# A change to a kernel

A Trainium2 kernel in raw Bass. Each change is traced through the code before it is run; then its result is given, and at the end why.

## The inputs

From the reference program:

~~~python
kernel_name = 'mk_xattn_seq_d4_seqx_r8_5ddb6a'
~~~

The reference program's inputs, by name, type and shape:

~~~text
x: float32 [16, 128, 256]
ctx_2048: float32 [16, 128, 256]
mask_BxS2_ik0: int32 [16, 128]
mask_1x1xSxS2_fc1: float32 [1, 1, 128, 128]
mask_Bx1xSxS2_ff1: float32 [16, 1, 128, 128]
L0_xattn_Wq: float32 [128, 128]
L0_xattn_Wk: float32 [128, 128]
L0_xattn_Wv: float32 [128, 128]
L0_xattn_Wo: float32 [128, 128]
L0_xattn_ln_q_g: float32 [128]
L0_xattn_ln_q_b: float32 [128]
L0_xattn_ln_kv_g: float32 [128]
L0_xattn_ln_kv_b: float32 [128]
L0_xattn_ffn_ln_g: float32 [128]
L0_xattn_ffn_ln_b: float32 [128]
L0_xattn_W1: float32 [128, 256]
L0_xattn_b1: float32 [256]
L0_xattn_W2: float32 [256, 128]
L0_xattn_b2: float32 [128]
L1_xattn_q_w: float32 [256, 256]
L1_xattn_q_b: float32 [256]
L1_xattn_kv_w: float32 [256, 512]
L1_xattn_kv_b: float32 [512]
L1_xattn_out_w: float32 [256, 256]
L1_xattn_out_b: float32 [256]
L1_xattn_postnorm_w: float32 [256]
L1_xattn_mlp_w1: float32 [256, 1024]
L1_xattn_mlp_b1: float32 [1024]
L1_xattn_mlp_w2: float32 [1024, 256]
L1_xattn_mlp_b2: float32 [256]
L2_xattn_ln1_scale: float32 [256]
L2_xattn_ln1_offset: float32 [256]
L2_xattn_wq1: float32 [256, 2048]
L2_xattn_bq1: float32 [2048]
L2_xattn_wk1: float32 [256, 2048]
L2_xattn_bk1: float32 [2048]
L2_xattn_wv1: float32 [256, 2048]
L2_xattn_bv1: float32 [2048]
L2_xattn_wo1: float32 [2048, 256]
L2_xattn_bo1: float32 [256]
L2_xattn_bias_k1: float32 [1, 1, 16, 128]
L2_xattn_bias_v1: float32 [1, 1, 16, 128]
L2_xattn_ln2_scale: float32 [256]
L2_xattn_ln2_offset: float32 [256]
L2_xattn_wq2: float32 [256, 2048]
L2_xattn_bq2: float32 [2048]
L2_xattn_wk2: float32 [256, 2048]
L2_xattn_bk2: float32 [2048]
L2_xattn_wv2: float32 [256, 2048]
L2_xattn_bv2: float32 [2048]
L2_xattn_wo2: float32 [2048, 256]
L2_xattn_bo2: float32 [256]
L2_xattn_bias_k2: float32 [1, 1, 16, 128]
L2_xattn_bias_v2: float32 [1, 1, 16, 128]
L2_xattn_ln_mlp_scale: float32 [256]
L2_xattn_ln_mlp_offset: float32 [256]
L2_xattn_w_fc1: float32 [256, 1024]
L2_xattn_b_fc1: float32 [1024]
L2_xattn_w_fc2: float32 [1024, 256]
L2_xattn_b_fc2: float32 [256]
L3_xattn_ln1_s: float32 [256]
L3_xattn_ln1_b: float32 [256]
L3_xattn_w_qkv: float32 [256, 768]
L3_xattn_b_qkv: float32 [768]
L3_xattn_w_ao: float32 [256, 256]
L3_xattn_b_ao: float32 [256]
L3_xattn_ln2_s: float32 [256]
L3_xattn_ln2_b: float32 [256]
L3_xattn_w_q: float32 [256, 256]
L3_xattn_b_q: float32 [256]
L3_xattn_w_kv: float32 [256, 512]
L3_xattn_b_kv: float32 [512]
L3_xattn_w_co: float32 [256, 256]
L3_xattn_b_co: float32 [256]
L3_xattn_ln3_s: float32 [256]
L3_xattn_ln3_b: float32 [256]
L3_xattn_w1: float32 [256, 1024]
L3_xattn_b1: float32 [1024]
L3_xattn_w2: float32 [1024, 256]
L3_xattn_b2: float32 [256]
~~~

## The kernel

This version passes the check below. Parts that the changes do not touch are left out, as marked.

~~~python
from contextlib import ExitStack
import numpy as np
import concourse.bass as bass
from concourse import mybir
F32 = mybir.dt.float32
F32R = mybir.dt.float32r
BF16 = mybir.dt.bfloat16
I32 = mybir.dt.int32
ALU = mybir.AluOpType
ACT = mybir.ActivationFunctionType
AX = mybir.AxisListType.X
P = 128
B = 16
D = 256
S = 128
H = 16
BANK = 512
SLOT = 32
# ... lines 19 to 40 left out
        self.ap, self.full, self.free, self.jobs = ap, full, free, jobs
# ... lines 42 to 81 left out
def load_constants(c):
    nc = c.nc
    loaded, made, shapes_loaded = (c.lasting(n) for n in ("constants_loaded", "constants_made", "shapes_loaded"))
    with nc.Block() as block:
# ... lines 86 to 97 left out
        def _(pool):
            pool.memset(c.ident[:, :], 0.0).then_inc(made, 1)
            pool.memset(c.ident_bf[:, :], 0.0).then_inc(made, 1)
            pool.memset(c.ones_bf[:, :], 1.0).then_inc(made, 1)
            pool.memset(c.minus_half[:, :], -0.5).then_inc(made, 1)
            pool.memset(c.epsilons[:, 0:1], 1e-5).then_inc(made, 1)
            pool.memset(c.epsilons[:, 1:2], 1e-6).then_inc(made, 1)
            pool.memset(c.quarter[:, :], 0.25).then_inc(made, 1)
            pool.memset(c.one[:, :], 1.0).then_inc(made, 1)
            pool.wait_ge(made, 8)
            for m in (c.ident, c.ident_bf):
# ... lines 109 to 115 stand in the diff
        sync.dma_start(c.w[name][:, :, :], c.dram[name]).then_inc(loaded, 16)
def inverse_root(pool, c, chain, at, value, out, eps, n):
    small = c.epsilons[:, 0 if eps == 1e-5 else 1:1 if eps == 1e-5 else 2].unsqueeze(1).to_broadcast([P, n, 1])
    pool.tensor_tensor(out=out, in0=value, in1=small, op=ALU.add).then_inc(chain, 1)
    pool.wait_ge(chain, at + 1)
    return pool.tensor_tensor(out=out, in0=out, in1=c.minus_half[:, 0:n].unsqueeze(2), op=ALU.pow)
def product(pe, out, left, right, start, stop):
    for n, (a, b) in enumerate(((0, 0), (1, 0), (0, 1))):
        last = pe.matmul(out, left[a], right[b], start=(start and n == 0), stop=(stop and n == 2))
# ... lines 125 to 127 left out
def carry_wait(act, c):
    c.carried = (c.carried + 1) % 8
    act.activation(c.waiter_act[:, c.carried:c.carried + 1], c.minus_half[:, 0:1], ACT.Copy)
def carry_wait_pool(pool, c):
    c.carried = (c.carried + 1) % 8
    pool.tensor_tensor(out=c.waiter_pool[:, c.carried:c.carried + 1], in0=c.one[:, :], in1=c.one[:, :], op=ALU.mult)
def norm_transposed(c, name, gamma, beta):
    nc = c.nc
    with ExitStack() as ctx:
        def sb(n, shape, dt=F32):
            return ctx.enter_context(nc.sbuf_tensor(f"{name}_{n}", shape, dt))
        sems = []
        def sem(n):
            sems.append(ctx.enter_context(nc.semaphore(f"{name}_{n}")))
            return sems[-1]
        stats = sb("stats", [P, 2, 6])
        mean_var = sb("mean_var", [P, 2, 2])
        rstd = sb("rstd", [P, 2, 1])
        xn = sb("xn", [P, 2, D])
        psum = [ctx.enter_context(nc.psum_tensor(f"{name}_psum{i}", [P, BANK], F32)) for i in range(2)]
        turned = [Bank(psum[i], sem(f"turned_full{i}"), sem(f"turned_free{i}"), 1) for i in range(2)]
        stats_done = sem("stats_done")
        var_done = sem("var_done")
        rstd_done = sem("rstd_done")
        pool_chain = sem("pool_chain")
        xn_done = sem("xn_done")
        ctx.callback(clear_semaphores, nc, sems)
        block = ctx.enter_context(nc.Block())
        def turn(s):
            return s.i + s.k // 2 + 1
# ... lines 158 to 220 left out
        def sb(n, shape, dt=F32):
            return ctx.enter_context(nc.sbuf_tensor(f"{name}_{n}", shape, dt))
        sems = []
        def sem(n):
            sems.append(ctx.enter_context(nc.semaphore(f"{name}_{n}")))
            return sems[-1]
# ... lines 227 to 348 left out
        self.scale = scale
# ... lines 350 to 380 left out
        def sb(n, shape, dt=F32):
            return ctx.enter_context(nc.sbuf_tensor(f"{z.name}_{n}", shape, dt))
        sems = []
        def sem(n):
            sems.append(ctx.enter_context(nc.semaphore(f"{z.name}_{n}")))
            return sems[-1]
        QK = sb("QK", [P, 2, z.ct * (z.nq + z.nk)])
        QT = [QK[:, p, 0:z.ct * z.nq].rearrange("p (t q) -> p t q", t=z.ct) for p in range(2)]
        KT = [QK[:, p, z.ct * z.nq:].rearrange("p (t k) -> p t k", t=z.ct) for p in range(2)]
# ... lines 390 to 398 left out
        V = sb("V", [P, 2, z.kt, H, SLOT])
        neg_max_T = sb("neg_max_T", [P, 2, z.nq], BF16)
        width = z.ct * P
        neg_max = sb("neg_max", [P, z.qt, H])
        neg_max_bf = sb("neg_max_bf", [P, z.qt, P], BF16)
        PT = sb("PT", [P, 3, BANK])
        ctx_den = sb("ctx_den", [P, 4, z.nq])
        rden = sb("rden", [P, z.qt, H, 1])
        ctx_q = sb("ctx_q", [P, z.qt, H, z.dh])
# ... lines 408 to 422 left out
            stats = sb("stats", [P, 4, 6])
            mean_var = sb("mean_var", [P, 4, 2])
            rstd = sb("rstd", [P, 4, 1])
            xn = sb("xn", [P, 4, P])
# ... lines 427 to 435 left out
            mask_in = sb("mask_in", [P, 2, 2, S])
            mask_mul = sb("mask_mul", [P, 2, 2, S])
            mask_add = sb("mask_add", [P, 2, 2, S])
# ... lines 439 to 444 left out
        banks = [ctx.enter_context(nc.psum_tensor(f"{z.name}_psum{i}", [P, BANK], F32)) for i in range(8)]
# ... lines 446 to 448 left out
        front = group(0, "front", 2, z.early_jobs + z.score_jobs + 1)
        turned = group(2, "turned", 2, z.turned_jobs)
# ... lines 451 to 460 left out
        set_up = sem("set_up")
        x_loaded = [sem(f"x_loaded{p}") for p in range(2)]
        mask_loaded = [sem(f"mask_loaded{p}") for p in range(2)]
        mask_made = sem("mask_made")
# ... lines 465 to 467 left out
        stats_done = sem("stats_done")
        var_done = sem("var_done")
        rstd_done = sem("rstd_done")
        rstd_part = sem("rstd_part")
        xn_done = sem("xn_done")
        scaled = sem("scaled")
# ... lines 474 to 479 left out
        max_done = sem("max_done")
        probs_ready = sem("probs_ready")
        rden_done = sem("rden_done")
# ... lines 483 to 657 left out
            def score(b, j):
                if masked:
                    bk, k = F(z.early_jobs + j)
                    pool.wait_ge(bk.free, bk.nth(b.n, k) + 1)
                    p = b.k % 2 if cross else 0
                    pool.tensor_tensor(out=by_head(s_biased[:, j % 2, :]), in0=by_head(s_masked[:, j % 2, :]),
                                       in1=all_heads(mask_add[:, p, 0, :]), op=ALU.add).then_inc(s_ready, 1)
# ... lines 665 to 771 left out
            def turn(b, _):
                bk, k = F(N_JOB)
                pe.wait_ge(max_done, b.times(3, 3))
                pe.wait_ge(bk.free, bk.nth(b.n, k))
                for q in range(z.qt):
                    last = pe.transpose(bk.ap[:, :].bitcast(BF16)[:, q * P:(q + 1) * P], neg_max_bf[:, q, :],
                                        c.ident_bf[:, :])
                last.then_inc(bk.full, 1)
# ... lines 780 to 1009 left out
            def maximum(b, j, src):
                per_tile = H // z.hk
                q, h = j // per_tile, j % per_tile * z.hk
                return dve.tensor_reduce(neg_max[:, q, h:h + z.hk], src.rearrange("p (h k) -> p h k", h=z.hk), AX,
                                         ALU.max, negate=True)
# ... lines 1015 to 1042 left out
            def turn(b, _):
                bk, k = F(N_JOB)
                dve.wait_ge(bk.full, bk.nth(b.n, k))
                dve.tensor_copy(neg_max_T[:, b.k % 2, :], bk.ap[:, :].bitcast(BF16)[:, 0:z.nq]).then_inc(bk.free, 1)
# ... lines 1047 to 1122 left out
        self.steps = steps
    def place(self, *stages):
        return {step: n for n, step in enumerate(step for step in self.steps if step[0] in stages)}
    def run(self, stages):
        for stage, *at in self.steps:
            if stage in stages:
                stages[stage](*at)
# ... lines 1130 to 1140 left out
    steps = []
# ... lines 1142 to 1163 left out
def attention2(c):
    nc = c.nc
    order = order2()
    scale = float(P) ** -0.5
    W = S + 1
    with ExitStack() as ctx:
        def sb(n, shape, dt=F32):
            return ctx.enter_context(nc.sbuf_tensor(f"l2_{n}", shape, dt))
        sems = []
        def sem(n):
            sems.append(ctx.enter_context(nc.semaphore(f"l2_{n}")))
            return sems[-1]
# ... lines 1176 to 1183 left out
        stats = sb("stats", [P, 4, 6])
        mean_var = sb("mean_var", [P, 4, 2])
        rstd = sb("rstd", [P, 4, 1])
        xn = sb("xn", [P, 4, D])
        n_full = sb("n_full", [P, 2, BANK])
        QT = sb("QT", [P, BANK])
        KT = sb("KT", [P, 4, W])
        V = c.values
        neg_max = sb("neg_max", [P, 4])
        probs = sb("probs", [P, 4, W])
        den = sb("den", [P, 4])
        rden = sb("rden", [P, 4])
        PT = sb("PT", [P, BANK])
        context = [sb(f"context_{n}", [P, BANK], F32R) for n in ("high", "low")]
# ... lines 1198 to 1205 left out
        set_up = sem("set_up")
# ... lines 1207 to 1210 left out
        stats_done, var_done = sem("stats_done"), sem("var_done")
        rstd_part, rstd_done = sem("rstd_part"), sem("rstd_done")
        xn_done, x_biased, n_ready = sem("xn_done"), sem("x_biased"), sem("n_ready")
# ... lines 1214 to 1216 left out
        s_full, max_done, exp_done = sem("s_full"), sem("max_done"), sem("exp_done")
        rden_done, probs_ready = sem("rden_done"), sem("probs_ready")
# ... lines 1219 to 1231 left out
        def batches(g):
            return slice(4 * g, 4 * g + 4)
# ... lines 1234 to 1301 left out
            def stats_root(n):
                pool.wait_ge(var_done, n + 1)
                inverse_root(pool, c, rstd_part, n, mean_var[:, :, 1:2], rstd[:, :, :], 1e-5, 4).then_inc(rstd_done, 1)
# ... lines 1305 to 1357 left out
            def turn(s):
                n = turn_at["turn", s]
                pe.wait_ge(probs_ready, s + 1)
                if n:
                    pe.wait_ge(t_free, n)
                for i in range(4):
                    last = pe.transpose(t_bank[:, i * S:(i + 1) * S], probs[:, i, 0:S], c.ident[:, :])
                last.then_inc(t_full, 1)
# ... lines 1366 to 1388 left out
            def normed(n, t):
                at = turn_at["normed", n, t]
                pe.wait_ge(xn_done, n + 1)
                if at:
                    pe.wait_ge(t_free, at)
                for i in range(4):
                    last = pe.transpose(t_bank[:, i * S:(i + 1) * S], xn[:, i, t * P:(t + 1) * P], c.ident[:, :])
                last.then_inc(t_full, 1)
# ... lines 1397 to 1440 left out
        def _(dve):
# ... lines 1442 to 1462 left out
            def turn(s):
                dve.wait_ge(t_full, turn_at["turn", s] + 1)
                if s:
                    dve.wait_ge(c_full, s)
                dve.tensor_copy(PT[:, :], t_bank[:, :]).then_inc(t_free, 1)
# ... lines 1468 to 1476 left out
            def value(u, i):
                dve.wait_ge(v_full, value_at["value", u, i] + 1)
                if u >= 2:
                    dve.wait_ge(c_full, 4 * (u - 2) + 4)
                dve.tensor_tensor(out=V[:, u % 2, i, :], in0=v_bank[:, :], in1=value_rows[:, u // 4 % 2, 0, :],
                                  op=ALU.add).then_inc(v_free, 1)
            def add(s, half):
# ... lines 1484 to 1488 left out
                dve.tensor_tensor(out=x, in0=x, in1=o_bank[:, :], op=ALU.add).then_inc(o_free, 1)
            def share(s):
                dve.wait_ge(exp_done, s + 1)
                dve.reciprocal(rden[:, :], den[:, :]).then_inc(rden_done, 1)
                dve.wait_ge(rden_done, s + 1)
# ... lines 1494 to 1499 left out
class Ring:
    def __init__(self, banks, full, free, place):
        self.banks, self.full, self.free, self.place = banks, full, free, place
    def __call__(self, *job):
        n = self.place[job]
# ... lines 1505 to 1514 stand in the diff
        def quad(stage, s):
            if 0 <= s < 4 * UNITS3:
                steps.append((stage, s // 4, s % 4))
        def projection(stage, ahead, t):
            n = (p + ahead) // 4
# ... lines 1520 to 1557 stand in the diff
        sems = []
        def sem(n):
            sems.append(ctx.enter_context(nc.semaphore(f"l3_{n}")))
            return sems[-1]
        mask_in = sb("mask_in", [P, 3, S])
        mask_mul = sb("mask_mul", [P, 3, S])
        mask_add = sb("mask_add", [P, 3, S])
        ctx_in = sb("ctx_in", [P, 2, 2, 4, S])
        stats = sb("stats", [P, 4, 6])
# ... lines 1567 to 1594 stand in the diff
        ctx_loaded = [sem(f"ctx_loaded{i}") for i in range(2)]
# ... lines 1596 to 1602 stand in the diff
        def is_cross(u):
# ... lines 1604 to 1620 stand in the diff
                src = c.dram["cross_mask"][u - B, 0] if is_cross(u) else c.dram["self_mask"][0]
                sync.dma_start(mask_in[:, mask_slot(u), :], src).then_inc(mask_loaded[mask_slot(u)], 16)
# ... lines 1623 to 1626 left out
            load_mask(0)
            for g in range(2):
# ... lines 1629 to 1687 stand in the diff
            def source(u):
                g = u // 4 % 4
                return ctx_in[:, g % 2, :, :, :] if is_cross(u) else c.nT[:, :, 4 * g:4 * g + 4, :]
            def source_ready(u):
                g = u // 4 % 4
# ... lines 1693 to 1768 stand in the diff
                last.then_inc(full, 1)
            order.run({"normed": normed, "query": query, "key": key, "value": value, "score": score, "turn": turn,
# ... lines 1771 to 1908 stand in the diff
    with ExitStack() as ctx:
        def sb(n, shape, dt=F32):
            return ctx.enter_context(nc.sbuf_tensor(n, shape, dt))
        c.x_flat = sb("x", [P, B * D])
        c.x = c.x_flat[:, :].rearrange("p (b d) -> p b d", b=B)
        c.cols = sb("cols", [P, N_COLS])
        c.rows = sb("rows", [P, N_ROWS])
        c.ident = sb("ident", [P, P])
# ... lines 1917 to 1921 left out
        c.one = sb("one", [P, 1])
        c.waiter = sb("waiter", [P, 1])
# ... lines 1924 to 1930 stand in the diff
        def col(name, t):
            at, n = COL_AT[name]
            return c.cols[:, at + t:at + t + 1]
        def row(name):
            return c.rows[:, ROW_AT[name]:ROW_AT[name] + ROW_LEN[name]]
        def pair(name):
            return c.rows[:, ROW_AT[name]:ROW_AT[name] + 2 * S].rearrange("p (s c) -> p s c", s=2).unsqueeze(2)\
# ... lines 1938 to 1944 stand in the diff
        c.l2_loaded = c.lasting("l2_loaded")
# ... lines 1946 to 1959 left out
        def tokens_T(scope, name, side="left"):
            return scope.enter_context(nc.sbuf_tensor(name, [P, 2 * B * S], F32, side=side))
        def by_batch(flat):
            return flat[:, :].rearrange("p (t b s) -> p t b s", t=2, b=B)
        with ExitStack() as mid:
            with ExitStack() as two:
                with ExitStack() as early:
# ... lines 1967 to 1970 left out
                    with ExitStack() as first:
                        c.acc_flat = tokens_T(first, "acc")
                        with nc.sbuf_tensor("pos", [P, 4, P], F32) as pos:
# ... lines 1974 to 1984 left out
                c.values = mid.enter_context(nc.sbuf_tensor("values", [P, 2, 4, BANK], F32))
# ... lines 1986 to 2017 left out
def laid_out(i):
# ... lines 2019 to 2068 left out
    rows = {
# ... lines 2070 to 2073 left out
        "l3_ao_b": g["L3_xattn_b_ao"], "l3_co_b": g["L3_xattn_b_co"], "l3_b2": g["L3_xattn_b2"],
    }
    a["rows"] = np.concatenate([rows[name] for name in ROWS])
    pe = positions().reshape(2, P, P).transpose(1, 0, 2)
# ... lines 2078 to 2084 stand in the diff
    import concourse.bacc as bacc
    from concourse.bass_utils import run_bass_kernel_spmd
# ... lines 2087 to 2094 left out
~~~

## The check

Each version is built for the chip and then run in the instruction-level simulator with its race detector on. The run must end, and the outputs must be finite and agree with the reference within bounds. A version can fail by a data race, a semaphore race, a deadlock, NaN or inf, wrong values, a read of memory that it has not written, or a refusal by the build. The simulator fills memory that was never written with NaN and refuses most reads of bytes that still belong to an earlier tile.

## Change 1, to the kernel above

~~~diff
--- before.py
+++ after.py
@@ -109,7 +109,7 @@
                 pool.affine_select(out=m[:, :], in_=m[:, :], compare_op=ALU.not_equal, fill=1.0, base=0,
                                    pattern=[[-1, P]], channel_multiplier=1).then_inc(made, 1)
             pool.wait_ge(shapes_loaded, 16)
-            pool.tensor_copy(c.select[:, :], c.shapes[:, 2 * H:]).then_inc(made, 1)
+            pool.tensor_copy(c.select[:, :], c.shapes[:, 2 * H:3 * H + 4]).then_inc(made, 1)
             pool.wait_ge(made, 11)
 def load_weights(sync, c, names, loaded):
     for name in names:
@@ -1505,10 +1505,10 @@
         i = n % len(self.banks)
         return self.banks[i], self.full[i], self.free[i], n // len(self.banks)
 UNITS3 = 2 * B
+SCORES3 = 6
 def order3():
-    stats_at = {n: 4 * n - 7 if n < 8 else 4 * n - 10 for n in range(12)}
     steps = []
-    for p in range(-7, UNITS3 + 8):
+    for p in range(-8, UNITS3 + 8):
         def unit(stage, behind, *rest):
             if 0 <= p - behind < UNITS3:
                 steps.append((stage, p - behind, *rest))
@@ -1520,38 +1520,59 @@
             if (p + ahead) % 4 == 0 and 0 <= n < 8:
                 steps.append((stage, n, t))
         def norm(stage, behind, *rest):
-            steps.extend((stage, n, *rest) for n, at in stats_at.items() if at == p - behind)
+            for n in range(12):
+                if p - behind == (4 * n - 7 if n < 8 else 4 * n - 9):
+                    steps.append((stage, n, *rest))
         for k in range(4):
             s = 4 * p + k
-            quad("score", s)
-            quad("turn", s - 2)
-            quad("bias", s)
             if k == 0:
-                unit("out", 2)
-                unit("blocks", -1, 0)
+                unit("context", 2)
+            if k == 1:
+                unit("context_T", 3)
+            if k == 2:
+                unit("untangle", 2)
+            if k < 3:
+                quad("product", s)
+                quad("mask", s)
+            quad("maximum", s - 1)
+            if k == 2:
+                quad("product", s + 1)
+                quad("mask", s + 1)
+            if k == 0:
                 projection("query", 4, 0)
                 projection("key", 3, 0)
                 norm("normed", 2, 0)
             if k == 1:
-                unit("context", 1)
                 projection("query", 4, 1)
                 projection("key", 3, 1)
                 norm("normed", 2, 1)
             if k == 2:
-                unit("value", -1)
-                unit("untangle", 1)
-                unit("blocks", -1, 1)
-                norm("scaled", 1)
-                norm("stats", 0)
+                unit("value", 0)
             if k == 3:
-                unit("share", 1)
-                unit("context_T", 1)
-            quad("probs", s)
+                unit("score", -1)
+            quad("turn", s - 3)
+            quad("exponents", s - 1)
+            quad("turned", s - 3)
+            if k == 0:
+                unit("added", 4)
+                unit("slots", 2)
+            if k == 1:
+                unit("reciprocal", 1)
+                unit("turned_T", 3)
+            if k == 3:
+                unit("share", 2)
+                unit("values", 0)
+                unit("out", 3)
+                unit("mask_of", -1)
+            norm("stats", 0, k)
+            norm("scaled", 1, k)
+            norm("biased", 2, k)
+            if k == 0:
+                norm("root", 1)
     return Order(steps)
 def attention3(c):
     nc = c.nc
     order = order3()
-    QUADS = 4 * UNITS3
     with ExitStack() as ctx:
         def sb(n, shape, dt=F32):
             return ctx.enter_context(nc.sbuf_tensor(f"l3_{n}", shape, dt))
@@ -1567,28 +1588,22 @@
         mean_var = sb("mean_var", [P, 4, 2])
         rstd = sb("rstd", [P, 4, 1])
         xn = sb("xn", [P, 4, D])
-        QT = sb("QT", [P, 2, 2, BANK])
+        q_bias = sb("q_bias", [P, 2, 2, 2])
+        QT = sb("QT", [P, 2, 2, 2, BANK])
         KT = sb("KT", [P, 2, 2, BANK])
-        blocks = sb("blocks", [P, 3, 8, S])
         V = sb("V", [P, 2, H, SLOT])
-        product_of = sb("product", [P, 2, 4, S])
-        probs = sb("probs", [P, 3, 4, S])
-        neg_max = sb("neg_max", [P, 3, 4])
+        probs = sb("probs", [P, SCORES3, 4, S])
+        neg_max = sb("neg_max", [P, SCORES3, 4])
         den = sb("den", [P, 2, H])
-        rden = sb("rden", [P, H, 1])
-        PT = sb("PT", [P, 4, BANK])
+        rden = sb("rden", [P, 2, H])
+        PT = sb("PT", [P, 2, 4, BANK])
         slots = sb("slots", [P, BANK])
-        ctx_q = sb("ctx_q", [P, H, 16])
+        ctx_q = sb("ctx_q", [P, D])
         ctx_T = sb("ctx_T", [P, 2, S])
         banks = [ctx.enter_context(nc.psum_tensor(f"l3_psum{i}", [P, BANK], F32)) for i in range(8)]
-        def ring(at, n, what, *stages):
-            return Ring(banks[at:at + n], [sem(f"{what}{i}_full") for i in range(n)],
-                        [sem(f"{what}{i}_free") for i in range(n)], order.place(*stages))
-        front = ring(0, 2, "front", "normed", "query", "key", "value")
-        score_ring = ring(2, 2, "score", "score")
-        turn_ring = ring(4, 2, "turn", "turn")
-        context_ring = ring(6, 1, "context", "context")
-        back = ring(7, 1, "back", "untangle", "context_T", "out")
+        score_banks = banks[0:4]
+        work = Ring(banks[4:8], [sem(f"work{i}_full") for i in range(4)], [sem(f"work{i}_free") for i in range(4)],
+                    order.place("context", "context_T", "untangle", "query", "key", "normed", "value", "turn", "out"))
         set_up = sem("set_up")
         mask_loaded = [sem(f"mask_loaded{i}") for i in range(3)]
         mask_made = sem("mask_made")
@@ -1596,7 +1611,8 @@
         stats_done, var_done = sem("stats_done"), sem("var_done")
         rstd_part, rstd_done = sem("rstd_part"), sem("rstd_done")
         xn_done, x_biased = sem("xn_done"), sem("x_biased")
-        blocks_done, max_done, exp_done = sem("blocks_done"), sem("max_done"), sem("exp_done")
+        score_full, product_done = sem("score_full"), sem("product_done")
+        mask_added, max_done, exp_done = sem("mask_added"), sem("max_done"), sem("exp_done")
         rden_done = sem("rden_done")
         ctx.callback(clear_semaphores, nc, sems)
         block = ctx.enter_context(nc.Block())
@@ -1604,17 +1620,18 @@
             return u >= B
         def mask_slot(u):
             return u % 2 if is_cross(u) else 2
-        def block_at(u, j):
-            n = 2 * u + j // 2
-            return n, n % 3
+        def masks_of(u):
+            return u - B + 1 if is_cross(u) else 0
         def batches(n):
             return slice(4 * (n % 4), 4 * (n % 4) + 4)
-        def filled(eng, ring_, *job):
-            _, full, _, k = ring_(*job)
+        def filled(eng, *job):
+            _, full, _, k = work(*job)
             eng.wait_ge(full, k + 1)
-        def emptied(eng, ring_, *job):
-            _, _, free, k = ring_(*job)
+        def emptied(eng, *job):
+            _, _, free, k = work(*job)
             eng.wait_ge(free, k + 1)
+        def four(ap):
+            return ap.unsqueeze(1).to_broadcast([P, 4, S])
         @block.sync
         def _(sync):
             def load_mask(u):
@@ -1629,59 +1646,62 @@
                 load_ctx(g)
             for u in range(B, B + 2):
                 load_mask(u)
-            def value(u):
+            def values(u):
                 if is_cross(u) and u % 4 == 3 and u // 4 < 6:
-                    filled(sync, front, "value", u)
+                    filled(sync, "value", u)
                     load_ctx(u // 4 - 2)
-            def bias(u, j):
-                if is_cross(u) and j == 3 and u + 2 < UNITS3:
-                    sync.wait_ge(mask_made, u - B + 2)
+            def mask_of(u):
+                if is_cross(u) and u + 2 < UNITS3:
+                    sync.wait_ge(mask_made, masks_of(u) + 1)
                     load_mask(u + 2)
-            order.run({"value": value, "bias": bias})
+            order.run({"values": values, "mask_of": mask_of})
         @block.gpsimd
         def _(pool):
             pool.memset(V[:, :, :, :], 0.0).then_inc(set_up, 1)
+            for a in range(2):
+                for t in range(2):
+                    pool.tensor_tensor(out=q_bias[:, a, t, :], in0=c.halves(16),
+                                       in1=c.col(f"l3_q_b{a + 1}", t).to_broadcast([P, 2]), op=ALU.mult)\
+                        .then_inc(set_up, 1)
             def make_mask(u):
-                i = mask_slot(u)
-                n = u - B if is_cross(u) else 0
+                i, n = mask_slot(u), max(u - B, 0)
                 pool.wait_ge(mask_loaded[i], 16 * (n // 2 + 1))
-                if is_cross(u) and n >= 2:
-                    pool.wait_ge(max_done, 4 * (u - 2) + 4)
-                pool.tensor_scalar(out=mask_mul[:, i, :], in0=mask_in[:, i, :], scalar1=-0.25, scalar2=None,
-                                   op0=ALU.mult)
-                pool.tensor_scalar(out=mask_add[:, i, :], in0=mask_in[:, i, :], scalar1=-10000.0, scalar2=10000.0,
+                if n >= 2:
+                    pool.wait_ge(product_done, 4 * (u - 2) + 4)
+                    pool.wait_ge(mask_added, 4 * (u - 2) + 4)
+                pool.tensor_scalar(out=mask_mul[:, i, :], in0=mask_in[:, i, :], scalar1=0.25, scalar2=None, op0=ALU.mult)
+                pool.tensor_scalar(out=mask_add[:, i, :], in0=mask_in[:, i, :], scalar1=10000.0, scalar2=-10000.0,
                                    op0=ALU.mult, op1=ALU.add).then_inc(mask_made, 1)
-            make_mask(0)
-            def stats_root(n):
-                pool.wait_ge(var_done, n + 1)
+            def mask_of(u):
+                if u == 0 or is_cross(u):
+                    make_mask(u)
+            def root(n):
+                pool.wait_ge(var_done, 4 * n + 4)
+                if n:
+                    pool.wait_ge(xn_done, 4 * n)
                 inverse_root(pool, c, rstd_part, n, mean_var[:, :, 1:2], rstd[:, :, :], 1e-5, 4).then_inc(rstd_done, 1)
-            def normed(n, t):
-                if n < 8 and t == 0:
-                    pool.wait_ge(xn_done, n + 1)
-                    x = c.x[:, batches(n), :]
-                    bias = c.row("l3_co_b" if n >= 4 else "l3_ao_b").unsqueeze(1).to_broadcast([P, 4, D])
-                    pool.tensor_tensor(out=x, in0=x, in1=bias, op=ALU.add).then_inc(x_biased, 1)
-            def make_blocks(u, t):
-                n, i = block_at(u, 2 * t)
-                g, at = u // 4, u % 4 * S
-                emptied(pool, front, "query", g, t)
-                if n >= 3:
-                    filled(pool, score_ring, "score", (n - 3) // 2, 1 + 2 * ((n - 3) % 2))
-                pool.tensor_tensor(out=blocks[:, i, :, :],
-                                   in0=QT[:, g % 2, t, at:at + S].unsqueeze(1).to_broadcast([P, 8, S]),
-                                   in1=c.head_mask(16)[:, 8 * t:8 * t + 8].unsqueeze(2).to_broadcast([P, 8, S]),
-                                   op=ALU.mult).then_inc(blocks_done, 1)
-                if t == 1 and is_cross(u + 1) and u + 1 < UNITS3:
-                    make_mask(u + 1)
-            order.run({"stats": stats_root, "normed": normed, "blocks": make_blocks})
+            def biased(n, i):
+                if n < 8:
+                    pool.wait_ge(xn_done, 4 * n + i + 1)
+                    x = c.x[:, n % 4 * 4 + i, :]
+                    pool.tensor_tensor(out=x, in0=x, in1=c.row("l3_co_b" if n >= 4 else "l3_ao_b"), op=ALU.add)\
+                        .then_inc(x_biased, 1)
+            def mask(u, r):
+                s = 4 * u + r
+                if r == 0:
+                    pool.wait_ge(mask_made, masks_of(u) + 1)
+                pool.wait_ge(product_done, s + 1)
+                pool.tensor_tensor(out=probs[:, s % SCORES3, :, :], in0=probs[:, s % SCORES3, :, :],
+                                   in1=four(mask_add[:, mask_slot(u), :]), op=ALU.add).then_inc(mask_added, 1)
+            order.run({"mask_of": mask_of, "root": root, "biased": biased, "mask": mask})
         @block.tensor
         def _(pe):
-            pe.wait_ge(set_up, 1)
+            pe.wait_ge(set_up, 5)
             pe.wait_ge(c.l3_loaded, 16 * len(WEIGHTS_3))
             def weight(u, which):
                 return c.w[f"l3_w{which}" + ("c" if is_cross(u) else "")]
-            def claim(ring_, *job):
-                bank, full, free, k = ring_(*job)
+            def claim(*job):
+                bank, full, free, k = work(*job)
                 if k:
                     pe.wait_ge(free, k)
                 return bank, full
@@ -1693,76 +1713,84 @@
                 if is_cross(u):
                     pe.wait_ge(ctx_loaded[g % 2], 32 * (g // 2 + 1))
             def normed(n, t):
-                pe.wait_ge(xn_done, n + 1)
-                bank, full = claim(front, "normed", n, t)
+                pe.wait_ge(xn_done, 4 * n + 4)
+                bank, full = claim("normed", n, t)
                 for i in range(4):
                     last = pe.transpose(bank[:, i * S:(i + 1) * S], xn[:, i, t * P:(t + 1) * P], c.ident[:, :])
                 last.then_inc(full, 1)
             def query(n, t):
-                emptied(pe, front, "normed", n, 0)
-                emptied(pe, front, "normed", n, 1)
-                bank, full = claim(front, "query", n, t)
+                emptied(pe, "normed", n, 0)
+                emptied(pe, "normed", n, 1)
+                bank, full = claim("query", n, t)
                 for k in range(2):
                     last = pe.matmul(bank[:, :], weight(4 * n, "q")[:, k, t * P:(t + 1) * P], c.nT[:, k, batches(n), :],
                                      start=(k == 0), stop=(k == 1))
                 last.then_inc(full, 1)
             def key(n, t):
                 source_ready(4 * n)
-                bank, full = claim(front, "key", n, t)
+                bank, full = claim("key", n, t)
                 for k in range(2):
                     last = pe.matmul(bank[:, :], weight(4 * n, "k")[:, k, t * P:(t + 1) * P], source(4 * n)[:, k, :, :],
                                      start=(k == 0), stop=(k == 1))
                 last.then_inc(full, 1)
             def value(u):
                 source_ready(u)
-                bank, full = claim(front, "value", u)
+                bank, full = claim("value", u)
                 for k in range(2):
                     last = pe.matmul(bank[:, 0:D], source(u)[:, k, u % 4, :], weight(u, "v")[:, k, :],
                                      start=(k == 0), stop=(k == 1))
                 last.then_inc(full, 1)
-            def score(u, j):
-                n, i = block_at(u, j)
-                g, t, at = u // 4, j // 2, u % 4 * S
-                pe.wait_ge(blocks_done, n + 1)
+            def score(u):
+                g, at = u // 4, u % 4 * S
                 if u % 4 == 0:
-                    emptied(pe, front, "key", g, t)
-                bank, full = claim(score_ring, "score", u, j)
+                    for t in range(2):
+                        emptied(pe, "query", g, t)
+                        emptied(pe, "key", g, t)
+                if u:
+                    pe.wait_ge(product_done, 4 * u)
+                for e in range(2):
+                    for t in range(2):
+                        m = 2 * e + t
+                        for r in range(4):
+                            rows = slice(32 * r, 32 * r + 32)
+                            last = pe.matmul(score_banks[r][:, m * S:(m + 1) * S], QT[rows, g % 2, t, e, at:at + S],
+                                             KT[rows, g % 2, t, at:at + S], start=True, stop=True)
+                last.then_inc(score_full, 1)
+            def turn(u, r):
+                s = 4 * u + r
+                pe.wait_ge(exp_done, s + 1)
+                bank, full = claim("turn", u, r)
                 for m in range(4):
-                    last = pe.matmul(bank[:, m * S:(m + 1) * S], blocks[:, i, j % 2 * 4 + m, :],
-                                     KT[:, g % 2, t, at:at + S], start=True, stop=True)
-                last.then_inc(full, 1)
-            def turn(u, j):
-                pe.wait_ge(exp_done, 4 * u + j + 1)
-                bank, full = claim(turn_ring, "turn", u, j)
-                for m in range(4):
-                    last = pe.transpose(bank[:, m * S:(m + 1) * S], probs[:, (4 * u + j) % 3, m, :], c.ident[:, :])
+                    last = pe.transpose(bank[:, m * S:(m + 1) * S], probs[:, s % SCORES3, m, :], c.ident[:, :])
                 last.then_inc(full, 1)
             def context(u):
-                emptied(pe, front, "value", u)
-                for j in range(4):
-                    emptied(pe, turn_ring, "turn", u, j)
-                bank, full = claim(context_ring, "context", u)
-                for j in range(4):
-                    for m in range(4):
-                        last = pe.matmul(bank[m * SLOT:(m + 1) * SLOT, j * S:(j + 1) * S], V[:, u % 2, 4 * j + m, :],
-                                         PT[:, j, m * S:(m + 1) * S], start=True, stop=True)
+                emptied(pe, "value", u)
+                for r in range(4):
+                    emptied(pe, "turn", u, r)
+                bank, full = claim("context", u)
+                for r in range(4):
+                    for e in range(2):
+                        for t in range(2):
+                            m = 2 * e + t
+                            last = pe.matmul(bank[m * SLOT:(m + 1) * SLOT, r * S:(r + 1) * S],
+                                             V[:, u % 2, 8 * t + 2 * r + e, :], PT[:, u % 2, r, m * S:(m + 1) * S],
+                                             start=True, stop=True)
                 last.then_inc(full, 1)
             def untangle(u):
-                emptied(pe, context_ring, "context", u)
-                bank, full = claim(back, "untangle", u)
-                for j in range(4):
-                    last = pe.transpose(bank[:, j * P:(j + 1) * P], slots[:, j * S:(j + 1) * S], c.ident[:, :])
+                emptied(pe, "context", u)
+                bank, full = claim("untangle", u)
+                for r in range(4):
+                    last = pe.transpose(bank[:, r * P:(r + 1) * P], slots[:, r * S:(r + 1) * S], c.ident[:, :])
                 last.then_inc(full, 1)
             def context_T(u):
-                emptied(pe, back, "untangle", u)
-                bank, full = claim(back, "context_T", u)
+                emptied(pe, "untangle", u)
+                bank, full = claim("context_T", u)
                 for t in range(2):
-                    last = pe.transpose(bank[:, t * S:(t + 1) * S],
-                                        ctx_q[:, 8 * t:8 * t + 8, :].rearrange("p h d -> p (h d)"), c.ident[:, :])
+                    last = pe.transpose(bank[:, t * S:(t + 1) * S], ctx_q[:, t * P:(t + 1) * P], c.ident[:, :])
                 last.then_inc(full, 1)
             def out(u):
-                emptied(pe, back, "context_T", u)
-                bank, full = claim(back, "out", u)
+                emptied(pe, "context_T", u)
+                bank, full = claim("out", u)
                 w = c.w["l3_wco" if is_cross(u) else "l3_wao"]
                 for t in range(2):
                     last = pe.matmul(bank[:, 0:D], ctx_T[:, t, :], w[:, t, :], start=(t == 0), stop=(t == 1))
@@ -1771,138 +1799,136 @@
                        "context": context, "untangle": untangle, "context_T": context_T, "out": out})
         @block.scalar
         def _(act):
+            act.wait_ge(set_up, 5)
             def bias(name, u, t):
                 return c.col(f"l3_{name}_b{2 if is_cross(u) else 1}", t)
             def normed(n, t):
-                bank, full, free, k = front("normed", n, t)
+                bank, full, free, k = work("normed", n, t)
                 a = n // 4 + 1
                 act.wait_ge(full, k + 1)
                 if 4 <= n < 8:
-                    filled(act, front, "value", 4 * (n - 4) + 3)
+                    filled(act, "value", 4 * (n - 4) + 3)
                 if n >= 8:
-                    filled(act, front, "query", n - 4, 1)
+                    filled(act, "query", n - 4, 1)
                 act.activation(c.nT[:, t, batches(n), :], bank[:, :].rearrange("p (b s) -> p b s", b=4), ACT.Identity,
                                bias=c.col(f"l3_ln{a}_b", t), scale=c.col(f"l3_ln{a}_g", t)).then_inc(free, 1)
             def query(n, t):
-                bank, full, free, k = front("query", n, t)
+                bank, full, free, k = work("query", n, t)
                 act.wait_ge(full, k + 1)
                 if n >= 2:
-                    act.wait_ge(blocks_done, 8 * (n - 2) + 8)
-                act.activation(QT[:, n % 2, t, :], bank[:, :], ACT.Identity, bias=bias("q", 4 * n, t), scale=1.0)\
-                    .then_inc(free, 1)
+                    act.wait_ge(score_full, 4 * (n - 2) + 4)
+                for e in range(2):
+                    last = act.activation(QT[:, n % 2, t, e, :], bank[:, :], ACT.Identity,
+                                          bias=q_bias[:, n // 4, t, e:e + 1], scale=c.halves(16)[:, e:e + 1])
+                last.then_inc(free, 1)
             def key(n, t):
-                bank, full, free, k = front("key", n, t)
+                bank, full, free, k = work("key", n, t)
                 act.wait_ge(full, k + 1)
                 if n >= 2:
-                    filled(act, score_ring, "score", 4 * (n - 2) + 3, 3)
+                    act.wait_ge(score_full, 4 * (n - 2) + 4)
                 act.activation(KT[:, n % 2, t, :], bank[:, :], ACT.Identity, bias=bias("k", 4 * n, t), scale=1.0)\
                     .then_inc(free, 1)
-            def turn(u, j):
-                if j % 2 == 0:
-                    bank, full, free, k = turn_ring("turn", u, j)
-                    act.wait_ge(full, k + 1)
-                    if u:
-                        filled(act, context_ring, "context", u - 1)
-                    act.activation(PT[:, j, :], bank[:, :], ACT.Copy).then_inc(free, 1)
-            def exponents(u, j):
-                s = 4 * u + j
+            def exponents(u, r):
+                s = 4 * u + r
                 act.wait_ge(max_done, s + 1)
-                if u >= 2 and j == 0:
+                if u >= 2 and r == 0:
                     act.wait_ge(rden_done, u - 1)
                 for m in range(4):
-                    p = probs[:, s % 3, m, :]
-                    h = 4 * j + m
-                    last = act.activation(p, p, ACT.Exp, bias=neg_max[:, s % 3, m:m + 1], scale=-1.0,
-                                          accum_out=den[:, u % 2, h:h + 1])
+                    p = probs[:, s % SCORES3, m, :]
+                    last = act.activation(p, p, ACT.Exp, bias=neg_max[:, s % SCORES3, m:m + 1], scale=1.0,
+                                          accum_out=den[:, u % 2, 4 * r + m:4 * r + m + 1])
                 last.then_inc(exp_done, 1)
-            def context(u):
-                bank, full, free, k = context_ring("context", u)
+            def turned(u, r):
+                if r >= 2:
+                    bank, full, free, k = work("turn", u, r)
+                    act.wait_ge(full, k + 1)
+                    if u >= 2:
+                        filled(act, "context", u - 2)
+                    act.activation(PT[:, u % 2, r, :], bank[:, :], ACT.Copy).then_inc(free, 1)
+            def slots_of(u):
+                bank, full, free, k = work("context", u)
                 act.wait_ge(full, k + 1)
                 if u:
-                    filled(act, back, "untangle", u - 1)
+                    filled(act, "untangle", u - 1)
                 act.activation(slots[:, :], bank[:, :], ACT.Copy).then_inc(free, 1)
-            def context_T(u):
-                bank, full, free, k = back("context_T", u)
+            def turned_T(u):
+                bank, full, free, k = work("context_T", u)
                 act.wait_ge(full, k + 1)
                 if u:
-                    filled(act, back, "out", u - 1)
+                    filled(act, "out", u - 1)
                 for t in range(2):
                     last = act.activation(ctx_T[:, t, :], bank[:, t * S:(t + 1) * S], ACT.Identity, bias=bias("v", u, t),
                                           scale=1.0)
                 last.then_inc(free, 1)
-            order.run({"normed": normed, "query": query, "key": key, "turn": turn, "probs": exponents,
-                       "context": context, "context_T": context_T})
+            order.run({"normed": normed, "query": query, "key": key, "exponents": exponents, "turned": turned,
+                       "slots": slots_of, "turned_T": turned_T})
         @block.vector
         def _(dve):
-            dve.wait_ge(set_up, 1)
-            def stats_of(n):
+            dve.wait_ge(set_up, 5)
+            def stats_of(n, i):
                 if n >= 4:
-                    emptied(dve, back, "out", 4 * (n - 4) + 3)
-                for i in range(4):
-                    last = dve.bn_stats(stats[:, i, :], c.x[:, n % 4 * 4 + i, :])
-                last.then_inc(stats_done, 1)
-                dve.wait_ge(stats_done, n + 1)
-                for i in range(4):
-                    last = dve.bn_aggr(mean_var[:, i, :], stats[:, i, :])
-                last.then_inc(var_done, 1)
-            def scaled(n):
+                    emptied(dve, "out", 4 * (n - 4) + i)
+                if n:
+                    dve.wait_ge(rstd_done, n)
+                dve.bn_stats(stats[:, i, :], c.x[:, n % 4 * 4 + i, :]).then_inc(stats_done, 1)
+                dve.wait_ge(stats_done, 4 * n + i + 1)
+                dve.bn_aggr(mean_var[:, i, :], stats[:, i, :]).then_inc(var_done, 1)
+            def scaled(n, i):
                 dve.wait_ge(rstd_done, n + 1)
-                if n:
-                    filled(dve, front, "normed", n - 1, 1)
-                for i in range(4):
-                    last = dve.scalar_tensor_tensor(out=xn[:, i, :], in0=c.x[:, n % 4 * 4 + i, :],
-                                                    scalar=mean_var[:, i, 0:1], in1=rstd[:, i, :].to_broadcast([P, D]),
-                                                    op0=ALU.subtract, op1=ALU.mult)
-                last.then_inc(xn_done, 1)
-            def value(u):
-                bank, full, free, k = front("value", u)
+                if n and i == 0:
+                    filled(dve, "normed", n - 1, 1)
+                dve.scalar_tensor_tensor(out=xn[:, i, :], in0=c.x[:, n % 4 * 4 + i, :],
+                                         scalar=mean_var[:, i, 0:1], in1=rstd[:, i, :].to_broadcast([P, D]),
+                                         op0=ALU.subtract, op1=ALU.mult).then_inc(xn_done, 1)
+            def product_of(u, r):
+                s = 4 * u + r
+                if r == 0:
+                    dve.wait_ge(mask_made, masks_of(u) + 1)
+                    dve.wait_ge(score_full, u + 1)
+                if s >= SCORES3:
+                    filled(dve, "turn", (s - SCORES3) // 4, (s - SCORES3) % 4)
+                dve.tensor_tensor(out=probs[:, s % SCORES3, :, :],
+                                  in0=score_banks[r][:, :].rearrange("p (m k) -> p m k", m=4),
+                                  in1=four(mask_mul[:, mask_slot(u), :]), op=ALU.mult).then_inc(product_done, 1)
+            def maximum(u, r):
+                s = 4 * u + r
+                dve.wait_ge(mask_added, s + 1)
+                dve.tensor_reduce(neg_max[:, s % SCORES3, :], probs[:, s % SCORES3, :, :], AX, ALU.max, negate=True)\
+                    .then_inc(max_done, 1)
+            def turned(u, r):
+                if r < 2:
+                    bank, full, free, k = work("turn", u, r)
+                    dve.wait_ge(full, k + 1)
+                    if u >= 2:
+                        filled(dve, "context", u - 2)
+                    dve.tensor_copy(PT[:, u % 2, r, :], bank[:, :]).then_inc(free, 1)
+            def values(u):
+                bank, full, free, k = work("value", u)
                 dve.wait_ge(full, k + 1)
                 if u >= 2:
-                    filled(dve, context_ring, "context", u - 2)
+                    filled(dve, "context", u - 2)
                 dve.tensor_copy(V[:, u % 2, :, 0:16], bank[:, 0:D].rearrange("p (h d) -> p h d", h=H)).then_inc(free, 1)
-            def score(u, j):
-                bank, full, free, k = score_ring("score", u, j)
-                if j == 0:
-                    dve.wait_ge(mask_made, max(u - B, 0) + 1 + is_cross(u))
-                dve.wait_ge(full, k + 1)
-                dve.tensor_tensor(out=product_of[:, j % 2, :, :], in0=bank[:, :].rearrange("p (m k) -> p m k", m=4),
-                                  in1=mask_mul[:, mask_slot(u), :].unsqueeze(1).to_broadcast([P, 4, S]), op=ALU.mult)\
-                    .then_inc(free, 1)
-            def bias(u, j):
-                s = 4 * u + j
-                emptied(dve, score_ring, "score", u, j)
-                if s >= 3:
-                    filled(dve, turn_ring, "turn", (s - 3) // 4, (s - 3) % 4)
-                for m in range(4):
-                    last = dve.tensor_tensor_reduce(out=probs[:, s % 3, m, :], in0=product_of[:, j % 2, m, :],
-                                                    in1=mask_add[:, mask_slot(u), :], scale=1.0, scalar=3.0e38,
-                                                    op0=ALU.add, op1=ALU.min, accum_out=neg_max[:, s % 3, m:m + 1])
-                last.then_inc(max_done, 1)
-            def turn(u, j):
-                if j % 2 == 1:
-                    bank, full, free, k = turn_ring("turn", u, j)
-                    dve.wait_ge(full, k + 1)
-                    if u:
-                        filled(dve, context_ring, "context", u - 1)
-                    dve.tensor_copy(PT[:, j, :], bank[:, :]).then_inc(free, 1)
+            def reciprocal(u):
+                dve.wait_ge(exp_done, 4 * u + 4)
+                dve.reciprocal(rden[:, u % 2, :], den[:, u % 2, :]).then_inc(rden_done, 1)
             def share(u):
-                bank, full, free, k = back("untangle", u)
-                dve.wait_ge(exp_done, 4 * u + 4)
-                dve.reciprocal(rden[:, :, 0], den[:, u % 2, :]).then_inc(rden_done, 1)
+                bank, full, free, k = work("untangle", u)
                 dve.wait_ge(full, k + 1)
                 dve.wait_ge(rden_done, u + 1)
                 if u:
-                    filled(dve, back, "context_T", u - 1)
-                dve.tensor_tensor(out=ctx_q[:, :, :], in0=bank[:, :].rearrange("p (h d) -> p h d", h=H)[:, :, 0:16],
-                                  in1=rden[:, :, :].to_broadcast([P, H, 16]), op=ALU.mult).then_inc(free, 1)
-            def out(u):
-                bank, full, free, k = back("out", u)
+                    filled(dve, "context_T", u - 1)
+                dve.tensor_tensor(out=ctx_q[:, :].rearrange("p (t x d) -> p x t d", t=2, x=8),
+                                  in0=bank[:, :].rearrange("p (x t d) -> p x t d", x=8, t=2)[:, :, :, 0:16],
+                                  in1=rden[:, u % 2, :].rearrange("p (x t) -> p x t", x=8).unsqueeze(3)
+                                  .to_broadcast([P, 8, 2, 16]), op=ALU.mult).then_inc(free, 1)
+            def added(u):
+                bank, full, free, k = work("out", u)
                 dve.wait_ge(full, k + 1)
-                dve.wait_ge(x_biased, u // 4 + 1)
+                dve.wait_ge(x_biased, u + 1)
                 x = c.x[:, u % B, :]
                 dve.tensor_tensor(out=x, in0=x, in1=bank[:, 0:D], op=ALU.add).then_inc(free, 1)
-            order.run({"stats": stats_of, "scaled": scaled, "value": value, "score": score, "bias": bias, "turn": turn,
-                       "share": share, "out": out})
+            order.run({"stats": stats_of, "scaled": scaled, "product": product_of, "maximum": maximum, "turned": turned,
+                       "values": values, "reciprocal": reciprocal, "share": share, "added": added})
 def build(nc, dram, out):
     c = Chip()
     c.nc, c.dram, c.out = nc, dram, out
@@ -1924,7 +1950,7 @@
         c.waiter_pool = sb("waiter_pool", [P, 8])
         c.waiter_act = sb("waiter_act", [P, 8])
         c.carried = 0
-        c.shapes = sb("shapes", [P, 2 * H + H + 4])
+        c.shapes = sb("shapes", [P, 2 * H + H + 4 + 6])
         c.select = sb("select", [P, H + 4], BF16)
         c.select16 = c.select[:, 0:H]
         c.select4 = c.select[:, H:H + 4]
@@ -1938,7 +1964,10 @@
                 .to_broadcast([P, 2, 2, S])
         def head_mask(dim):
             return c.shapes[:, 0:H] if dim == 8 else c.shapes[:, H:2 * H]
-        c.col, c.row, c.pair, c.head_mask = col, row, pair, head_mask
+        def halves(dim):
+            at = 3 * H + 4
+            return c.shapes[:, at:at + 2] if dim == 16 else c.shapes[:, at + 2:at + 6]
+        c.col, c.row, c.pair, c.head_mask, c.halves = col, row, pair, head_mask, halves
         c.w = {}
         c.lasting = lambda n: ctx.enter_context(nc.semaphore(n))
         c.l1_loaded = c.lasting("l1_weights_loaded")
@@ -2078,7 +2107,8 @@
     a["pos"] = np.concatenate([pe, pe], 1)
     p, h = np.arange(P)[:, None], np.arange(H)[None, :]
     n4 = np.arange(4)[None, :]
-    a["shapes"] = np.concatenate([p // 8 == h, p // 16 == h % 8, (p < 32) & (p % 16 == h), (p < 8) & (p % 4 == n4)],
+    a["shapes"] = np.concatenate([p // 8 == h, p // 16 == h % 8, (p < 32) & (p % 16 == h), (p < 8) & (p % 4 == n4),
+                                  p % 32 // 16 == n4[:, 0:2], p % 32 // 8 == n4],
                                  1).astype(np.float32)
     return {k: np.ascontiguousarray(v) for k, v in a.items()}
 def kernel(**inputs):
~~~

### Trace

1. Hunks in order.
- Constants: `c.select` copies `c.shapes[:, 2 * H:3 * H + 4]`. `shapes` grows by 6 columns, and `halves` is added.
- `order3`: new step list. Score is one step per unit, norm steps carry `k`, and the n >= 8 offset moves from -10 to -9.
- Buffers: `blocks` and `product` are removed. QT gains an e dimension, `probs`/`neg_max` get 6 slots, PT and rden are doubled, `q_bias` is new.
- PSUM: score banks 0..3, and one `work` ring on banks 4..7 for nine stages.
- Semaphores: `score_full`, `product_done`, `mask_added` are new, and `set_up` reaches 5.
- Bodies of sync, Pool, PE, ACT and DVE are rewritten.

2. Constants. The concatenation is 16+16+16+4+2+4 = 58, and `2 * H + H + 4 + 6` = 58. `select` takes 32:52 = 20 columns, matching `[P, H + 4]`. `halves(16)` is 52:54, which is `p % 32 // 16 == n4[:, 0:2]`. The load of `shapes` is left out, but Pool waits `shapes_loaded` in that block. Widths agree.

3. Space. In KiB: QT +8, probs +6, PT +8, blocks -12, product -4, so about +6 net. The total cannot be formed from the printed lines.

4. Head mapping. Score: tile t, row group r, half e give head 8t+2r+e, stored at m = 2e+t. QT is scaled by `halves` and biased by `q_bias` = halves*b, so the other half of the 32 rows is zero. Context reads `V[:, u % 2, 8 * t + 2 * r + e, :]`. After untangle the column is 128r+64e+32t+d, which is "(x t d)" with x = 2r+e, d = 32. `ctx_q` "(t x d)" gives 8t+x, and rden index 4r+m = 2x+t. All consistent. Sign: 0.25·mask·score + 10000·mask - 10000, negated maximum, Exp with scale 1.0. Also consistent.

5. Do the score matmuls collide in PSUM? The Trainium skill's PSUM page warns that different row tiles may not write one bank at once. Here row group r writes only `score_banks[r]`, so each bank sees one row tile. `score(u)` waits `product_done >= 4u` before overwriting. That closes it.

6. Buffer reuse. `product(s)` for s >= 6 waits turn(s-6) full, which follows the exponents and the mask of that slot. PT waits context(u-2); slots waits untangle(u-1); ctx_q waits context_T(u-1); ctx_T waits out(u-1). den waits `rden_done >= u-1`, meaning reciprocal(u-2). QT and KT wait `score_full >= 4(n-2)+4`. `make_mask` waits both `product_done` and `mask_added` of unit u-2. No unordered pair appears.

7. Counts. `set_up` is 1+4 = 5. `mask_made` is 1 after u=0 and 2 after u=16, and `masks_of(16) + 1` = 2. `x_biased` increments once per (n, i), so `u + 1` fits. stats(8,3) at p=23, k=3 needs added(19), which sits at p=23, k=0.

8. Forward waits in the list. `scaled(n, 0)` stands before `root(n)` in the same k=0. root is on Pool, and nothing on Pool before it needs that scaled step; its own waits are stats(n,3) and scaled(n-1,3). It does not block.

9. The `work` ring. `claim` waits `free >= k`, so job j needs the evacuation of job j-4. Evacuations: context by slots (k=0, late), context_T by turned_T (k=1, late), untangle by share (k=3), value by values (k=3), turn by turned (same k), and query, key and normed by ACT at the same step. out goes to `unit("added", 4)`, late in k=0 of the next p. Question: can four ring jobs pass between out and the step that frees it?

10. Usual p. After out at k=3 come context and at most one of query/key/normed at k=0, then turn, then context_T at k=1. With one projection-type job, context_T is the fourth after out, and `added` was already placed in k=0. With none, untangle is the fourth. Both close.

11. Coincidence of two such jobs. query falls at p = 4n-4, key at p = 4n-3, normed at 4n-5 for n < 8, so those three never share p. For n >= 8, normed is at 4n-9+2 = 4n-7, which is 1 mod 4, the same residue as key. At p=25: key has (25+3) = 28, n = 7, within `0 <= n < 8`. normed has p-2 = 23 = 4·8-9, n = 8. Both occur. At p=29 key would be n = 8, excluded, so p=25 is the only such point.

12. Ring order there: out(21) at p=24, k=3 (job j), with no ring job after it in that k. Then at p=25, k=0: context(23) j+1, key(7,0) j+2, normed(8,0) j+3, and turn for s-3 = 97, which is turn(24,1), j+4. Turn takes the bank of out(21), so PE waits on the free increment of added(21).

13. DVE at p=25, k=0 runs product(100), maximum(99), then `turned` (24,1), and only then added(21). In `turned`, `if r < 2` holds for r=1, so DVE executes `dve.wait_ge(full, k + 1)` for turn(24,1), which PE has not issued. The increment PE needs comes from `dve.tensor_tensor(out=x, in0=x, in1=bank[:, 0:D], op=ALU.add).then_inc(free, 1)`, later in the same DVE queue. PE waits for DVE and DVE for PE: a closed cycle. Timing cannot alter it, since each engine runs its steps in list order.

14. Do other positions share the fault? At p=25, k=1, key(7,1) is four after key(7,0), normed(8,1) after normed(8,0), and turn after turn; untangle needs turned_T, already placed. out needs share, which stands just before it. These close.

15. Operand legality. DVE reads one PSUM input per instruction, Pool touches only SBUF, ScalarE scale and bias are [P,1] slices. The share operands have three free dimensions, as `pair` has elsewhere. No refusal is visible.

16. Weighing: mapping, counts and reuse hold. The cycle at p=25 is met on every schedule, and no earlier fault was found. The forecast is that the kernel hangs in layer 3 with PE at turn(24,1) and DVE at turned(24,1).

Verdict before the run: it deadlocks (chance of passing: 4 in 100).

### Result

The version deadlocked.

~~~text
DeadlockException: Deadlock detected!
simulate(): machine quiescent with 16 timeline(s) still parked — deadlock:
  Core 0: ACT waits for PE, PE waits for ACT.
  The program has branches, so an instruction said to be still to come may never run.
  Core 0: ACT is stuck at I-26267 (EventSemaphore, just before kernel.py:1829): l3_work3_full (Sem111) is 65 and must be >= 66. PE I-24635 (Matmult, kernel.py:1733) would add 1, but comes 9 instructions after I-24624, where PE is stuck; 20 more instructions would add to it.
  Core 0: PE is stuck at I-24624 (Matmult, kernel.py:1764): l3_work1_free (Sem109) is 64 and must be >= 65. ACT I-26280 (Activation, kernel.py:1847) would add 1, but comes 10 ins
~~~

## Trying a fix

Steps 12 and 13 found it: PE's `l3_work1_free` >= 65 is turn(24,1), job 261, short of `added(21)`. ACT's `l3_work3_full` >= 66 is key(7,1), job 263. The named line 1847 frees only job 265. `added` must precede `turned` on DVE.

~~~diff
--- before.py
+++ after.py
@@ -1553,7 +1553,8 @@
             quad("turn", s - 3)
             quad("exponents", s - 1)
+            if k == 0:
+                unit("added", 4)
             quad("turned", s - 3)
             if k == 0:
-                unit("added", 4)
                 unit("slots", 2)
             if k == 1:
~~~

DVE now frees out(21) before it waits for turn(24,1). The added step waits only for an out issued at k=3 of the previous p and for an older `x_biased`, so it closes no new cycle. Ring numbering, counts and space stay the same. At p=25 the other evacuations are at most three jobs out of order, and the tail from p=32 closes too. A race or wrong values hidden behind the hang remain the main risk. Chance of passing: 88 in 100.

The patched version passed the check.

The pass confirms that `unit("added", 4)` before `quad("turned", s - 3)` cures the deadlock, with no later one behind it; nothing ran on a chip. It gives up only the freedom of `turned` on DVE to go before the wait for `out`. One phrase is corrected: "The named line 1847 frees only job 265". That line serves every `turned` with `r >= 2`; the named instruction is read as job 265.

## Why change 1 failed

Each engine runs its list in order, so in a shared ring an evacuation must stand before any wait on the job that reclaims its bank. The lists come from the code, and the Trainium skill's PSUM page calls the VectorE queue strict FIFO.

Before the change, `out` used the one-bank ring `back` and turns used `turn_ring`, so no turn could reclaim the bank of an `out`. The single `work` ring removed that separation. A chip would hang too (not run).

The trace in hindsight. Steps 11 to 13 decided it. Step 10 is false in "With none, untangle is the fourth". Without a projection job the four after `out` are context, turn, context_T and the turn of `k == 1`; untangle is fifth. `added` still stands earlier, so that case closes. Step 13 puts DVE at `turned(24,1)`; the printed message does not show DVE, so this rests on the code, and the pass of a patch that only moves `added` bears it out. Step 2 leaves the load of `shapes` open, and step 3 the space total. The build reaching simulation settles the space, and the patched version keeps the mapping, counts and reuse of steps 4 to 7.

To carry over. When several stages share one ring of PSUM banks in a fixed step list, number the ring jobs at every step where optional stages coincide. Check that each bank's evacuation stands, in the evacuating engine's list, before any wait on the job that reclaims the bank or on work that the claiming engine issues after that job.
